# Pacing of the routing-table scatter DMAs, and the waits on their completion semaphores

A Trainium2 kernel in raw Bass, reviewed for correctness before it was run.

## The reference

~~~python
import numpy as np
import jax
import jax.numpy as jnp
def _softmax(x, axis=-1):
    return jax.nn.softmax(x, axis=axis)
def _gelu(x):
    return jax.nn.gelu(x, approximate=True)
def _silu(x):
    return jax.nn.silu(x)
def _sigmoid(x):
    return jax.nn.sigmoid(x)
def _layernorm(x, axis=-1, eps=1e-05):
    m = jnp.mean(x, axis=axis, keepdims=True)
    v = jnp.var(x, axis=axis, keepdims=True)
    return (x - m) / jnp.sqrt(v + eps)
def _scatter_add(tgt, idx, src, axis=0):
    return tgt.at[idx].add(src)
def _segment_sum(src, seg, n):
    return jax.ops.segment_sum(src, seg, n)
kernel_name = 'mk_seq_postln_d1_jaxref_r4_19c1e3'
def setup_inputs(seed: int=0):
    np.random.seed(seed)
    _w = jnp.asarray
    def _L0_attn_setup():
        import jax, jax.numpy as jnp
        import numpy as np
        B, S, H_DIM = (2, 512, 512)
        N_HEADS, D_HEAD = (16, 128)
        key = jax.random.key(seed)
        k1, k2, k3 = jax.random.split(key, 3)
        x = jax.random.normal(k1, (B, S, H_DIM), dtype=jnp.float32)
        w_qkv = jax.random.normal(k2, (H_DIM, 3 * N_HEADS * D_HEAD), dtype=jnp.float32) * 0.02
        w_o = jax.random.normal(k3, (N_HEADS * D_HEAD, H_DIM), dtype=jnp.float32) * 0.02
        return {'x': x, 'w_qkv': w_qkv, 'w_o': w_o}
    _L0_attn_in = _L0_attn_setup()
    def _L0_ffn_setup():
        import math
        import jax, jax.numpy as jnp
        import numpy as np
        from jax import lax
        D = 512
        I = 256
        E = 32
        K = 4
        NG = 8
        TKG = 3
        NSH = 2
        SCALE = 2.5
        CF = 1.25
        B, S = (2, 512)
        def _router(x, router_w, e_bias):
            scores = jax.nn.sigmoid(x @ router_w.T)
            sc = scores + e_bias[None, :]
            T = x.shape[0]
            gs = sc.reshape(T, NG, E // NG)
            group_scores = lax.top_k(gs, 2)[0].sum(-1)
            _, gidx = lax.top_k(group_scores, TKG)
            gmask = jnp.zeros((T, NG), sc.dtype).at[jnp.arange(T)[:, None], gidx].set(1.0)
            smask = jnp.repeat(gmask, E // NG, axis=1)
            masked = jnp.where(smask > 0, sc, 0.0)
            _, topk_idx = lax.top_k(masked, K)
            topk_w = jnp.take_along_axis(scores, topk_idx, axis=1)
            topk_w = topk_w / (topk_w.sum(-1, keepdims=True) + 1e-20)
            topk_w = topk_w * SCALE
            return (topk_idx.astype(jnp.int32), topk_w)
        def _moe_forward(hidden_states, router_w, e_bias, W_gate, W_up, W_down, shared_gate, shared_up, shared_down):
            b, s, d = hidden_states.shape
            T = b * s
            C = int(math.ceil(CF * T / E))
            EC = E * C
            x = hidden_states.reshape(T, d)
            topk_idx, topk_w = _router(x, router_w, e_bias)
            expert_flat = topk_idx.reshape(-1)
            w_flat = topk_w.reshape(-1)
            tok_flat = jnp.repeat(jnp.arange(T, dtype=jnp.int32), K)
            sort_ix = jnp.argsort(expert_flat)
            e_sorted = expert_flat[sort_ix]
            tok_s = tok_flat[sort_ix]
            w_s = w_flat[sort_ix]
            counts = jnp.zeros(E, jnp.int32).at[e_sorted].add(1)
            group_start = jnp.concatenate([jnp.zeros(1, jnp.int32), jnp.cumsum(counts)[:-1].astype(jnp.int32)])
            pos = jnp.arange(T * K, dtype=jnp.int32) - group_start[e_sorted]
            valid = pos < C
            dest = e_sorted * C + jnp.where(valid, pos, 0)
            slots_token = jnp.zeros(EC, jnp.int32).at[dest].add(jnp.where(valid, tok_s, 0))
            slots_w = jnp.zeros(EC, w_s.dtype).at[dest].add(jnp.where(valid, w_s, 0.0))
            Xp = x[slots_token].reshape(E, C, d)
            G = jnp.einsum('ecd,edi->eci', Xp, W_gate)
            U = jnp.einsum('ecd,edi->eci', Xp, W_up)
            Y = jnp.einsum('eci,eid->ecd', jax.nn.silu(G) * U, W_down)
            Yf = Y.reshape(EC, d) * slots_w[:, None]
            out = jnp.zeros((T, d), x.dtype).at[slots_token].add(Yf)
            shared = jax.nn.silu(x @ shared_gate.T) * (x @ shared_up.T) @ shared_down.T
            return (out + shared).reshape(b, s, d)
        key = jax.random.key(seed)
        ks = jax.random.split(key, 8)
        def rn(k, shape, scale=0.02):
            return jax.random.normal(k, shape, jnp.float32) * scale
        return {'hidden_states': jax.random.normal(ks[0], (B, S, D), jnp.float32), 'router_w': rn(ks[1], (E, D)), 'e_bias': jnp.zeros((E,), jnp.float32), 'W_gate': rn(ks[2], (E, D, I)), 'W_up': rn(ks[3], (E, D, I)), 'W_down': rn(ks[4], (E, I, D)), 'shared_gate': rn(ks[5], (I * NSH, D)), 'shared_up': rn(ks[6], (I * NSH, D)), 'shared_down': rn(ks[7], (D, I * NSH))}
    _L0_ffn_in = _L0_ffn_setup()
    _d = {'L0_attn_x': _L0_attn_in['x'], 'L0_attn_w_qkv': _L0_attn_in['w_qkv'], 'L0_attn_w_o': _L0_attn_in['w_o'], 'L0_ffn_router_w': _L0_ffn_in['router_w'], 'L0_ffn_e_bias': _L0_ffn_in['e_bias'], 'L0_ffn_W_gate': _L0_ffn_in['W_gate'], 'L0_ffn_W_up': _L0_ffn_in['W_up'], 'L0_ffn_W_down': _L0_ffn_in['W_down'], 'L0_ffn_shared_gate': _L0_ffn_in['shared_gate'], 'L0_ffn_shared_up': _L0_ffn_in['shared_up'], 'L0_ffn_shared_down': _L0_ffn_in['shared_down']}
    _x0 = _d['L0_attn_x']
    _d['L0_attn_x'] = jax.random.normal(jax.random.fold_in(jax.random.key(seed), 1), (4, 1024, 512), dtype=_x0.dtype)
    del _x0
    return _d
def reference(L0_attn_x, L0_attn_w_qkv, L0_attn_w_o, L0_ffn_router_w, L0_ffn_e_bias, L0_ffn_W_gate, L0_ffn_W_up, L0_ffn_W_down, L0_ffn_shared_gate, L0_ffn_shared_up, L0_ffn_shared_down):
    def _L0_attn_ref(x, w_qkv, w_o):
        import jax, jax.numpy as jnp
        import numpy as np
        B, S, H_DIM = (2, 512, 512)
        N_HEADS, D_HEAD = (16, 128)
        b, s, _ = x.shape
        qkv = jnp.einsum('bsh,hf->bsf', x, w_qkv)
        qkv = qkv.reshape(b, s, 3, N_HEADS, D_HEAD)
        q, k, v = (qkv[:, :, 0], qkv[:, :, 1], qkv[:, :, 2])
        q = q.transpose(0, 2, 1, 3)
        k = k.transpose(0, 2, 1, 3)
        v = v.transpose(0, 2, 1, 3)
        scores = jnp.einsum('bhqd,bhkd->bhqk', q, k) / jnp.sqrt(jnp.float32(D_HEAD))
        probs = jax.nn.softmax(scores, axis=-1)
        values = jnp.einsum('bhqk,bhkd->bhkd', probs, v)
        values = values.transpose(0, 2, 1, 3).reshape(b, s, N_HEADS * D_HEAD)
        out = jnp.einsum('bsf,fh->bsh', values, w_o)
        return out
    def _L0_ffn_ref(hidden_states, router_w, e_bias, W_gate, W_up, W_down, shared_gate, shared_up, shared_down):
        import math
        import jax, jax.numpy as jnp
        import numpy as np
        from jax import lax
        D = 512
        I = 256
        E = 32
        K = 4
        NG = 8
        TKG = 3
        NSH = 2
        SCALE = 2.5
        CF = 1.25
        B, S = (2, 512)
        def _router(x, router_w, e_bias):
            scores = jax.nn.sigmoid(x @ router_w.T)
            sc = scores + e_bias[None, :]
            T = x.shape[0]
            gs = sc.reshape(T, NG, E // NG)
            group_scores = lax.top_k(gs, 2)[0].sum(-1)
            _, gidx = lax.top_k(group_scores, TKG)
            gmask = jnp.zeros((T, NG), sc.dtype).at[jnp.arange(T)[:, None], gidx].set(1.0)
            smask = jnp.repeat(gmask, E // NG, axis=1)
            masked = jnp.where(smask > 0, sc, 0.0)
            _, topk_idx = lax.top_k(masked, K)
            topk_w = jnp.take_along_axis(scores, topk_idx, axis=1)
            topk_w = topk_w / (topk_w.sum(-1, keepdims=True) + 1e-20)
            topk_w = topk_w * SCALE
            return (topk_idx.astype(jnp.int32), topk_w)
        def _moe_forward(hidden_states, router_w, e_bias, W_gate, W_up, W_down, shared_gate, shared_up, shared_down):
            b, s, d = hidden_states.shape
            T = b * s
            C = int(math.ceil(CF * T / E))
            EC = E * C
            x = hidden_states.reshape(T, d)
            topk_idx, topk_w = _router(x, router_w, e_bias)
            expert_flat = topk_idx.reshape(-1)
            w_flat = topk_w.reshape(-1)
            tok_flat = jnp.repeat(jnp.arange(T, dtype=jnp.int32), K)
            sort_ix = jnp.argsort(expert_flat)
            e_sorted = expert_flat[sort_ix]
            tok_s = tok_flat[sort_ix]
            w_s = w_flat[sort_ix]
            counts = jnp.zeros(E, jnp.int32).at[e_sorted].add(1)
            group_start = jnp.concatenate([jnp.zeros(1, jnp.int32), jnp.cumsum(counts)[:-1].astype(jnp.int32)])
            pos = jnp.arange(T * K, dtype=jnp.int32) - group_start[e_sorted]
            valid = pos < C
            dest = e_sorted * C + jnp.where(valid, pos, 0)
            slots_token = jnp.zeros(EC, jnp.int32).at[dest].add(jnp.where(valid, tok_s, 0))
            slots_w = jnp.zeros(EC, w_s.dtype).at[dest].add(jnp.where(valid, w_s, 0.0))
            Xp = x[slots_token].reshape(E, C, d)
            G = jnp.einsum('ecd,edi->eci', Xp, W_gate)
            U = jnp.einsum('ecd,edi->eci', Xp, W_up)
            Y = jnp.einsum('eci,eid->ecd', jax.nn.silu(G) * U, W_down)
            Yf = Y.reshape(EC, d) * slots_w[:, None]
            out = jnp.zeros((T, d), x.dtype).at[slots_token].add(Yf)
            shared = jax.nn.silu(x @ shared_gate.T) * (x @ shared_up.T) @ shared_down.T
            return (out + shared).reshape(b, s, d)
        return _moe_forward(hidden_states, router_w, e_bias, W_gate, W_up, W_down, shared_gate, shared_up, shared_down)
    x = L0_attn_x
    x = _layernorm(x + _L0_attn_ref(x, L0_attn_w_qkv, L0_attn_w_o), axis=-1)
    x = _layernorm(x + _L0_ffn_ref(x, L0_ffn_router_w, L0_ffn_e_bias, L0_ffn_W_gate, L0_ffn_W_up, L0_ffn_W_down, L0_ffn_shared_gate, L0_ffn_shared_up, L0_ffn_shared_down), axis=-1)
    return x
_drawn_inputs = setup_inputs
def setup_inputs(seed=0):
    import zlib
    import numpy as np
    out = dict(_drawn_inputs(seed))
    spreads = {'L0_ffn_e_bias': (0.0, 0.327)}
    factors = {'L0_ffn_router_w': 2.972,
     'L0_ffn_W_gate': 2.773,
     'L0_ffn_W_up': 2.702,
     'L0_ffn_W_down': 2.709}
    for name, (base, spread) in spreads.items():
        noise = np.random.default_rng([zlib.crc32(name.encode()), seed]).standard_normal(out[name].shape)
        drawn = base * np.exp(spread * noise) if base else spread * noise
        out[name] = jnp.asarray(drawn.astype(out[name].dtype))
    for name, factor in factors.items():
        out[name] = (out[name] * factor).astype(out[name].dtype)
    return out
~~~

## The kernel before

This version passed the check below.

Parts that the change does not touch are left out, as marked.

~~~python
from contextlib import ExitStack
import concourse.bass as bass
from concourse import mybir
F32 = mybir.dt.float32
F32R = mybir.dt.float32r
U32 = mybir.dt.uint32
BF16 = mybir.dt.bfloat16
ALU = mybir.AluOpType
ACT = mybir.ActivationFunctionType
AX_X = mybir.AxisListType.X
P = 128
NB = 512
HI, LO = 0, 1
PASSES = ((HI, HI), (HI, LO), (LO, HI))
class Since:
    def __init__(self, eng):
        self.eng = eng
    def wait_ge(self, sem, value):
        if not (isinstance(value, int) and value <= 0):
            self.eng.wait_ge(sem, value)
def attention(nc, norm1, x, xT, w_qkv, w_o, y):
    B, S, D = x.shape
    F = w_o.shape[0]
    DH = 128
    H = F // DH
    M = B * H
    C = D // P
    T = S // P
    HALVES = S // NB
    PAIRS = M // 2
    PB = H // 2
    SCALE = float(DH) ** -0.5
    Q, K, V = range(3)
    G = 3 * HALVES
    assert T == 8 and HALVES == 2 and PB == T and C == 4
    with ExitStack() as ctx:
        def sb(name, shape, dt=F32):
            return ctx.enter_context(nc.sbuf_tensor(name, shape, dt))
        def sem(name):
            return ctx.enter_context(nc.semaphore(name))
# ... lines 41 to 60 left out
        W_AFTER = (0, T // 2 - 1, T - 3)
# ... lines 62 to 65 left out
        p_s = ctx.enter_context(nc.psum_tensor("p_s", [P, 2, S], F32))
        p_g = ctx.enter_context(nc.psum_tensor("p_g", [P, 2, NB], F32))
        p_o = ctx.enter_context(nc.psum_tensor("p_o", [P, 2, NB], F32))
# ... lines 69 to 109 left out
        def _(sp):
# ... lines 111 to 122 left out
            def load_x(k):
                on_sp.wait_ge(act_x, k)
                on_sp.wait_ge(pool_x, k)
                sp.dma_start(x_raw[:, 0], xT_dram[:, bass.ds(k, 1)].rearrange("p o c t -> p (o c) t"))\
                    .then_inc(in_x, 16)
            def pair(b, k, last=False, more_x=True, first=False):
                i = b * PB + k
                for s in range(2):
# ... lines 131 to 164 left out
            with sp.Fori(1, B - 1) as b:
# ... lines 166 to 168 left out
                pair(b, PB - 1)
            pair(B - 1, 0, more_x=False)
            with sp.Fori(1, PB - 1) as k:
                pair(B - 1, k, more_x=False)
            pair(B - 1, PB - 1, last=True, more_x=False)
            on_sp.wait_ge(dve_p, T * M)
            norm1.load(sp, y, 0, 0)
# ... lines 176 to 180 left out
        def pairs(eng, pair):
# ... lines 182 to 185 left out
            with eng.Fori((B - 1) * PB, PAIRS - 1) as i:
                pair(i, more_x=False)
            pair(PAIRS - 1, more_x=False)
        def is_last(i):
            return isinstance(i, int) and i == PAIRS - 1
# ... lines 191 to 195 left out
        def _(pool):
            on_pool = Since(pool)
            def lo_w(m, r):
                on_pool.wait_ge(act_w, 3 * m + r + 1)
                pool.tensor_tensor(w_sb[:, LO, r], w_raw[:, r], rounded(w_sb[:, HI, r]), ALU.subtract)\
                    .then_inc(pool_w, 1)
            def lo_wo(m, r):
                on_pool.wait_ge(act_wo, m + 1)
                pool.tensor_tensor(wo_sb[:, r, LO], wo_raw[:, r], rounded(wo_sb[:, r, HI]), ALU.subtract)\
                    .then_inc(pool_wo, 1)
            def lo_x(k):
                on_pool.wait_ge(act_x, k + 1)
                par, at = x_piece(k)
                for c in range(C):
# ... lines 210 to 523 left out
RSQRT_SEED = 0x5F3759DF
NEWTON = 3
# ... lines 526 to 533 left out
KEPT = []
class Norm1:
    EPS = 1e-5
    def __init__(self, nc, ctx, D):
        self.stack = ExitStack()
        def sb(name, shape, dt=F32):
            return self.stack.enter_context(nc.sbuf_tensor(name, shape, dt))
        def sem(name):
            return self.stack.enter_context(nc.semaphore(name))
# ... lines 543 to 574 left out
class Handover:
    def __init__(self, nc, ctx, E, D, I, C_SLOTS):
        self.c_slots = C_SLOTS
def route_and_share(nc, norm1, ready, y, router_wT, e_bias, gate_T, up_T, down_T, weights, x2, acc, table, C_SLOTS):
    norm1.routing = (y, router_wT, e_bias, (gate_T, up_T, down_T), x2, table)
def experts(nc, ready, weights, x2, acc, C_SLOTS):
    KEPT[-1].experts = (weights, C_SLOTS)
def last_norm(nc, acc, out):
    norm1 = KEPT.pop()
    with norm1.stack:
        after_attention(nc, norm1, acc, out)
def after_attention(nc, norm1, acc, out):
    y, router_wT, e_bias, shared_w, x2, table = norm1.routing
    weights, C_SLOTS = norm1.experts
    N, D = y.shape
    E = router_wT.shape[1]
    I = shared_w[0].shape[1]
    IE = weights[0].shape[2]
    KC, IC, EC = D // P, I // P, IE // P
    TT = NB // P
    TURNS = N // NB
    TOPK, NG, TKG, GE, ROUTED = 4, 8, 3, E // 8, 2.5
    HALF = C_SLOTS // 2
    COLS = 2 * E
    NOBODY = 2.0 * N
    RING = 4
    GU = 2 * KC * IE
    WORDS = GU + EC * D
    assert KC == 4 and IC == 4 and EC == 2 and GE == 4 and TURNS == 8
    EARLY = (0, 2, 4, 6, 7)
    LATE = (1, 3, 5)
    PARTS_OF = {0: 0, 2: 1, 4: 0, 6: 1, 7: 0, 1: 0, 3: 1, 5: 0}
    X2_OF = {0: (0, 0), 2: (1, 0), 4: (0, 1), 6: (1, 1), 1: (2, 0), 3: (2, 1), 5: (2, 2), 7: (2, 3)}
    with ExitStack() as ctx:
        def sb(name, shape, dt=F32):
            return ctx.enter_context(nc.sbuf_tensor(name, shape, dt))
        def ps(name, shape):
            return ctx.enter_context(nc.psum_tensor(name, shape, F32))
        def sem(name):
            return ctx.enter_context(nc.semaphore(name))
# ... lines 615 to 618 left out
        hb = sb("hb", [P, 2, IC, NB], F32R)
        ehb = sb("ehb", [P, 2, 2, EC * C_SLOTS], F32R)
        wd_sb = parts[:, 1].rearrange("p a k t -> p (a k t)")\
            .rearrange("p (q a k d) -> p q a k d", q=2, a=2, k=EC)
# ... lines 623 to 637 left out
        out_rows = [as_rows(arena[:, 0]), as_rows(arena[:, 1]), as_rows(arena[:, 2]), norm1.y[0][:], norm1.x2[0][:],
                    as_rows(arena[:, 4])]
        exT = sb("exT", [P, 2, KC, C_SLOTS])
        esg = sb("esg", [P, 2, EC * C_SLOTS])
        ehf = sb("ehf", [P, 2, EC * C_SLOTS])
        slots = sb("slots", [HALF, 2 * E, 2])
        who = sb("who", [HALF, 2 * E], U32)
# ... lines 645 to 655 left out
        n_shift = sb("n_shift", [P, 2, TT])
        o_scale = sb("o_scale", [P, TURNS, TT])
        o_shift = sb("o_shift", [P, TURNS, TT])
        logit = sb("logit", [P, TT, E])
        prob = sb("prob", [P, TT, E])
# ... lines 661 to 673 left out
        ei = sb("ei", [P, TT, 8], U32)
        hot = sb("hot", [P, TT, TOPK, E])
        chosen = sb("chosen", [P, TT, E], BF16)
        tmp = sb("tmp", [P, TT, TOPK, E])
        wk = sb("wk", [P, TT, TOPK])
        wsum = sb("wsum", [P, TT])
        winv = sb("winv", [P, TT])
        taken = sb("taken", [P, E])
        pos = sb("pos", [P, TT, E])
        pos_k = sb("pos_k", [P, TT, TOPK])
        second = sb("second", [P, TT, TOPK])
        column = sb("column", [P, TT, TOPK])
        slot = sb("slot", [P, 2, TT, TOPK], U32)
        token = sb("token", [P, TT, TOPK])
        entry = sb("entry", [P, 2, TT, TOPK, 2])
        p_t = ps("p_t", [P, 2, NB])
        p_rc = ps("p_rc", [P, 2, NB])
# ... lines 691 to 699 left out
        out_a = [sem(f"out_a{q}") for q in range(3)]
        out_t = [sem(f"out_t{q}") for q in range(2)]
        in_t = sem("in_t")
        act_s, dve_s, pool_s = sem("act_s"), sem("dve_s"), sem("pool_s")
# ... lines 704 to 723 left out
        TURN_ORDER = tuple((c, False) for c in range(TURNS)) + tuple((c, True) for c in LATE)
        SHARE_ORDER = EARLY + LATE
        OUT_ORDER = (0, 2, 1, 4, 6, 3, 7, 5)
        OUT_BUF = {0: 0, 2: 1, 1: 2, 4: 3, 6: 4, 3: 5, 7: 0, 5: 1}
        OUT_USE = {c: 0 if c not in (7, 5) else 1 for c in range(TURNS)}
# ... lines 729 to 744 left out
        def transposed(b):
            return p_t[:, b, 0:2 * C_SLOTS].rearrange("p (k s) -> p k s", k=2)
        def expert_hidden(e, r):
            return p_f[:, e % 2, r, 0:EC * C_SLOTS]
        def tile_t(j):
            return p_t[:, j % 2].rearrange("p (k t) -> p k t", k=KC)
# ... lines 751 to 754 left out
        def _(sp):
            on_sp = Since(sp)
            def load_shared(f):
                for r in range(2):
                    sp.dma_start(s_raw[:, r, :, cols(f)],
                                 shared_w[r].rearrange("(k p) i -> p k i", p=P)[:, :, cols(f)])\
                        .then_inc(in_s[f], 16)
            def load_y(c):
                on_sp.wait_ge(act_ln, TT * (c - 2))
                sp.dma_start(y_buf[c % 2], rows_of(y, c)).then_inc(in_y[c % 2], 16)
            def store_x(c):
                q, k = X2_OF[c]
                if c > 0:
                    on_sp.wait_ge(act_ln, TT * c)
                sp.dma_start(rows_of(x2, c), x2_buf[q]).then_inc(out_x[q], 16)
                if c in LATE:
                    sp.dma_start(rows_of(acc, c), x2_buf[q]).then_inc(out_a[q], 16)
            def store_a(c):
                q, k = X2_OF[c]
                on_sp.wait_ge(dve_a, TT * (share(c) + 1))
                sp.dma_start(rows_of(acc, c), x2_buf[q]).then_inc(out_a[q], 16)
            def load_expert(e):
                before = e - RING
                for r in range(2):
                    on_sp.wait_ge(pe_ef, 2 * before + r + 1)
                    sp.dma_start(gate_up_of(e)[:, r], weights[r][e].rearrange("(k p) i -> p k i", p=P))\
                        .then_inc(in_ew[e % RING][r], 16)
                on_sp.wait_ge(act_wd, before + 1)
                on_sp.wait_ge(dve_wd, before + 1)
                sp.dma_start(down_of(e), weights[2][e].rearrange("(k p) d -> p k d", p=P))\
                    .then_inc(in_ew[e % RING][2], 16)
            sp.dma_start(r_raw[:], router_wT.rearrange("(k p) e -> p k e", p=P)).then_inc(in_r, 16)
            load_shared(0)
            load_y(1)
            load_shared(1)
            load_shared(2)
            load_shared(3)
            sp.dma_start(bias[:], e_bias.partition_broadcast(P)).then_inc(in_b, 16)
            for h in range(2):
                two = slice(2 * h, 2 * h + 2)
                sp.dma_start(s_raw[:, 2, two], shared_w[2].rearrange("(k p) i -> p k i", p=P)[:, two])\
                    .then_inc(in_d[h], 16)
            load_y(2)
            store_x(0)
            sp.wait_ge(pool_c, 4)
            sp.dma_start(table.rearrange("(p n) w -> p n w", p=P), empty[:]).then_inc(out_e, 16)
            store_x(1)
            load_y(3)
            sp.wait_ge(act_s, 7)
            sp.wait_ge(dve_s, 5)
            sp.wait_ge(pool_s, 2)
            load_expert(0)
            load_expert(1)
            for u in EARLY[0:3]:
                store_x(u + 2)
                if u + 4 < TURNS:
                    load_y(u + 4)
                store_x(u + 3)
                if u + 5 < TURNS:
                    load_y(u + 5)
                store_a(u)
            store_a(6)
            sp.wait_ge(out_a[1], 32)
            sp.wait_ge(out_x[1], 32)
            sp.wait_ge(pe_r, 6)
            load_expert(2)
            load_expert(3)
            for q in range(3):
                sp.wait_ge(out_x[q], 16 * (4 if q == 2 else 2))
            for q in range(2):
                sp.wait_ge(out_t[q], 16 * TT * TOPK * (TURNS // 2))
            sp.dma_start(slots[:], table.rearrange("(p n) w -> p n w", p=HALF)).then_inc(in_t, 16)
            store_a(7)
            for e in range(RING, E):
                load_expert(e)
            def load_late(c):
                i = LATE.index(c)
                if i < 2:
                    e = E - RING + i
                    sp.wait_ge(pe_ef, 2 * e + 2)
                    sp.wait_ge(act_wd, e + 1)
                    sp.wait_ge(dve_wd, e + 1)
                else:
                    sp.wait_ge(pe_t, TT * (t_index(LATE[0], True) + 1))
                sp.dma_start(x2_late[i % 2], rows_of(x2, c)).then_inc(in_late[i % 2], 16)
            def load_o(c):
                q = OUT_BUF[c]
                on_sp.wait_ge(out_o[q], 16 * OUT_USE[c])
                sp.dma_start(out_rows[q], rows_of(acc, c)).then_inc(in_o[q], 16)
            def store_o(c, tiles=range(TT)):
                q = OUT_BUF[c]
                i = OUT_ORDER.index(c)
                on_sp.wait_ge(act_o, TT * i + tiles[-1] + 1)
                at = slice(tiles[0], tiles[-1] + 1)
                sp.dma_start(rows_of(out_v, c)[:, at], out_rows[q][:, at]).then_inc(out_o[q], 16)
            load_late(1)
            load_late(3)
            for h in range(2):
                sp.wait_ge(out_ey[h], 16 * E)
            sp.wait_ge(pe_ef, 2 * E)
            sp.wait_ge(act_wd, E)
            sp.wait_ge(dve_wd, E)
            load_o(0)
            load_late(5)
            for c in (2, 1, 4, 6, 3):
                load_o(c)
            store_o(0)
            store_o(2)
            load_o(7)
            load_o(5)
            for c in (1, 4, 6, 3, 7):
                store_o(c)
            store_o(5, range(0, 2))
            store_o(5, range(2, 4))
            for q in range(len(out_rows)):
                sp.wait_ge(out_o[q], {0: 32, 1: 48}.get(q, 16))
        @block.gpsimd
        def _(pool):
            on_pool = Since(pool)
            pool.memset(ident[:], 0.0).then_inc(pool_c, 1)
            pool.wait_ge(pool_c, 1)
            pool.affine_select(out=ident[:], in_=ident[:], compare_op=ALU.not_equal, fill=1.0, base=0,
                               pattern=[[-1, P]], channel_multiplier=1).then_inc(pool_c, 1)
            pool.memset(every[:], 1.0).then_inc(pool_c, 1)
            pool.memset(empty[:], NOBODY).then_inc(pool_c, 1)
            pool.wait_ge(pool_c, 3)
            pool.affine_select(out=before[:], in_=every[:], compare_op=ALU.is_gt, fill=0.0, base=0,
                               pattern=[[1, P]], channel_multiplier=-1).then_inc(pool_c, 1)
            pool.iota(iota_e[:], [[1, E]], base=0, channel_multiplier=0,
                      allow_small_or_imprecise_dtypes=True).then_inc(pool_c, 1)
            pool.iota(iota_g[:], [[1, NG]], base=0, channel_multiplier=0,
                      allow_small_or_imprecise_dtypes=True).then_inc(pool_c, 1)
            pool.iota(token[:], [[P, TT], [0, TOPK]], base=-NB, channel_multiplier=1,
                      allow_small_or_imprecise_dtypes=True).then_inc(pool_c, 1)
            pool.memset(taken[:], 0.0).then_inc(pool_c, 1)
            for h in range(2):
                two = slice(2 * h, 2 * h + 2)
                pool.wait_ge(act_s, 6 + h)
                pool.tensor_tensor(s_sb[:, LO, 2, two], s_raw[:, 2, two], rounded(s_sb[:, HI, 2, two]),
                                   ALU.subtract).then_inc(pool_s, 1)
            pool.wait_ge(out_e, 16)
            for c in range(TURNS):
                on_pool.wait_ge(dve_e, c + 1)
                for j in range(TT):
                    for k in range(TOPK):
                        pool.indirect_dma_start(
                            table, bass.IndirectOffsetOnAxis(slot[:, c % 2, j, k:k + 1], 0),
                            entry[:, c % 2, j, k], None,
                            bounds_check=C_SLOTS * E - 1, oob_is_err=False).then_inc(out_t[c % 2], 16)
            def gather(e):
                on_pool.wait_ge(pe_et, 2 * (e - 1))
                for h in range(2):
                    pool.indirect_dma_start(xg[:, e % 2, h], None, x2,
                                            bass.IndirectOffsetOnAxis(who[:, 2 * e + h:2 * e + h + 1], 0),
                                            bounds_check=N - 1, oob_is_err=False).then_inc(in_ex[e % 2][h], 16)
            def add(e):
                for h in range(2):
                    on_pool.wait_ge(act_ey, 2 * e + h + 1)
                    for g in range(2):
                        on_pool.wait_ge(out_ey[g], 16 * e)
                    pool.indirect_dma_start(acc, bass.IndirectOffsetOnAxis(who[:, 2 * e + h:2 * e + h + 1], 0),
                                            yo[:, e % 2, h], None, bounds_check=N - 1, oob_is_err=False,
                                            compute_op=ALU.add).then_inc(out_ey[h], 16)
            pool.wait_ge(act_ln, TT * 6)
            pool.wait_ge(dve_who, 1)
            for e in range(4):
                gather(e)
            for q in range(3):
                pool.wait_ge(out_a[q], 16 * (4 if q == 2 else 2))
            for e in range(E):
                if e + 4 < E:
                    gather(e + 4)
                add(e)
        @block.scalar
        def _(act):
            on_act = Since(act)
            def hi_shared(f):
                act.wait_ge(in_s[f], 32)
                act.copy(s_sb[:, HI, 0:2, :, cols(f)], s_raw[:, 0:2, :, cols(f)]).then_inc(act_s, 1)
            def hi_shared_down(h):
                two = slice(2 * h, 2 * h + 2)
                act.wait_ge(in_d[h], 16)
                act.copy(s_sb[:, HI, 2, two], s_raw[:, 2, two]).then_inc(act_s, 1)
            def write_x(c):
                q, k = X2_OF[c]
                on_act.wait_ge(dve_st, c)
                on_act.wait_ge(out_x[q], 16 * k)
                on_act.wait_ge(out_a[q], 16 * k)
                if q == 2:
                    on_act.wait_ge(pe_t, TT * (c - 1))
                for j in range(TT):
                    act.activation(x2_buf[q][:, j], y_buf[c % 2][:, j], ACT.Identity,
                                   bias=n_shift[:, c % 2, j:j + 1], scale=n_scale[:, c % 2, j:j + 1])\
                        .then_inc(act_ln, 1)
            def hi_t(c, j, late=False):
                t = t_index(c, late)
                on_act.wait_ge(pe_t, TT * t + j + 1)
                if split(c, late):
                    n = share(c)
                    if j == 0 and c == 3:
                        on_act.wait_ge(pe_ey, 2 * E)
                    elif j == 0:
                        on_act.wait_ge(pe_f, IC * {7: 3, 1: 5}.get(c, n - 1))
                    to = parts[:, PARTS_OF[c], HI, :, cols(j)]
                else:
                    if j == 0:
                        on_act.wait_ge(pe_r, c - 1)
                    to = xT_plain[:, :, cols(j)]
                act.copy(to, tile_t(j)).then_inc(act_t, 1)
            def sigmoid_r(c):
                on_act.wait_ge(dve_m, c)
                if split(c, False):
                    on_act.wait_ge(dve_r, share(c) + 1)
                    act.activation(prob[:], logit[:], ACT.Sigmoid).then_inc(act_r, 1)
                else:
                    on_act.wait_ge(pe_r, c + 1)
                    act.activation(prob[:], p_r[:, :, 0], ACT.Sigmoid).then_inc(act_r, 1)
            def hidden(n, f):
# ... lines 973 to 1102 left out
        def _(dve):
# ... lines 1104 to 1107 left out
            def lo_shared(f):
                dve.wait_ge(act_s, 2 + f)
                tt(s_sb[:, LO, 0:2, :, cols(f)], s_raw[:, 0:2, :, cols(f)], rounded(s_sb[:, HI, 0:2, :, cols(f)]),
                   ALU.subtract).then_inc(dve_s, 1)
            def stats(rows, tiles, scale, shift):
                for j in tiles:
                    link.then(dve.bn_stats(bn[:, j], rows[:, j]))
                link.settle_idle(spare[:])
                for j in tiles:
                    link.then(dve.bn_aggr(mv[:, j], bn[:, j]))
                link.settle()
                at = slice(tiles[0], tiles[-1] + 1)
                ln_rsqrt(dve, link, norm1.EPS, mv[:, at, 1], small[:, 0, at], scale, small[:, 2, at])
                return stt(out=shift, in0=mv[:, at, 0], scalar=-1.0, in1=scale, op0=ALU.mult, op1=ALU.mult)
            def norm(c):
                on_dve.wait_ge(in_y[c % 2], 16 * (c // 2 + 1))
                on_dve.wait_ge(act_ln, TT * (c - 2))
                stats(y_buf[c % 2], range(TT), n_scale[:, c % 2], n_shift[:, c % 2]).then_inc(dve_st, 1)
            def norm_o(c, tiles=range(TT)):
                q = OUT_BUF[c]
                on_dve.wait_ge(in_o[q], 16 * (OUT_USE[c] + 1))
                if c in LATE:
                    on_dve.wait_ge(dve_a, TT * share(c) + tiles[-1] + 1)
                at = slice(tiles[0], tiles[-1] + 1)
                stats(out_rows[q], tiles, o_scale[:, c, at], o_shift[:, c, at]).then_inc(dve_o, 1)
            def lo_t(c, j, late=False):
                on_dve.wait_ge(act_t, TT * t_index(c, late) + j + 1)
                two = parts[:, PARTS_OF[c], :, :, cols(j)]
                tt(two[:, LO], tile_t(j), rounded(two[:, HI]), ALU.subtract).then_inc(dve_t, 1)
            def add_logits(c):
                on_dve.wait_ge(pe_r, c + 1)
                on_dve.wait_ge(act_r, c)
                dve.tensor_reduce(logit[:], p_r.rearrange("p t a e -> p t e a"), AX_X, ALU.add).then_inc(dve_r, 1)
            def choose_groups(c):
                on_dve.wait_ge(act_r, c + 1)
                ro.step(tt(sc[:], prob[:], bias[:].unsqueeze(1).to_broadcast([P, TT, E]), ALU.add))
                quad = sc[:].rearrange("p t (g q i) -> p (t g) q i", q=2, i=2)
                ro.then(tt(pair_hi[:], quad[:, :, :, 0], quad[:, :, :, 1], ALU.max))
                ro.step(tt(pair_lo[:], quad[:, :, :, 0], quad[:, :, :, 1], ALU.min))
                ro.then(tt(top1[:], pair_hi[:, :, 0], pair_hi[:, :, 1], ALU.max))
                ro.then(tt(top2[:], pair_hi[:, :, 0], pair_hi[:, :, 1], ALU.min))
                ro.step(tt(top2b[:], pair_lo[:, :, 0], pair_lo[:, :, 1], ALU.max))
                ro.step(tt(top2[:], top2[:], top2b[:], ALU.max))
                ro.then(tt(gscore[:].rearrange("p t g -> p (t g)"), top1[:], top2[:], ALU.add))
                ro.settle_idle(spare[:])
                for j in range(TT):
                    ro.then(dve.max(g8[:, j], gscore[:, j]))
                ro.settle_idle(spare[:])
                for j in range(TT):
                    ro.then(dve.max_index(gi[:, j], g8[:, j], gscore[:, j]))
                ro.settle()
            def choose_experts(c):
                ro.step(tt(g_hot[:], gi[:, :, 0:TKG].unsqueeze(3).to_broadcast([P, TT, TKG, NG]),
                           iota_g[:].unsqueeze(1).unsqueeze(1).to_broadcast([P, TT, TKG, NG]), ALU.is_equal))
                ro.step(dve.tensor_reduce(g_mask[:], g_hot[:].rearrange("p t k g -> p t g k"), AX_X, ALU.max))
                ro.then(tt(masked[:].rearrange("p t (g i) -> p (t g) i", i=GE),
                           sc[:].rearrange("p t (g i) -> p (t g) i", i=GE),
                           g_mask[:].rearrange("p t g -> p (t g)").unsqueeze(2).to_broadcast([P, TT * NG, GE]),
                           ALU.mult))
                ro.settle_idle(spare[:])
                for j in range(TT):
                    ro.then(dve.max(e8[:, j], masked[:, j]))
                ro.settle_idle(spare[:])
                for j in range(TT):
                    ro.then(dve.max_index(ei[:, j], e8[:, j], masked[:, j]))
                ro.settle()
            def weigh(c):
                par = c % 2
                on_dve.wait_ge(pe_c, c)
                on_dve.wait_ge(out_t[par], 16 * TT * TOPK * (c // 2))
                ro.step(tt(hot[:], ei[:, :, 0:TOPK].unsqueeze(3).to_broadcast([P, TT, TOPK, E]),
                           iota_e[:].unsqueeze(1).unsqueeze(1).to_broadcast([P, TT, TOPK, E]), ALU.is_equal))
                ro.then(dve.tensor_reduce(chosen[:], hot[:].rearrange("p t k e -> p t e k"), AX_X, ALU.max))
                ro.step(tt(tmp[:], hot[:], prob[:].unsqueeze(2).to_broadcast([P, TT, TOPK, E]), ALU.mult))
                ro.step(dve.tensor_reduce(wk[:], tmp[:], AX_X, ALU.add))
                dve.nop().then_inc(dve_m, 1)
                ro.step(dve.tensor_reduce(wsum[:], wk[:], AX_X, ALU.add))
                ro.step(ts(winv[:], wsum[:], 1e-20, None, ALU.add))
                ro.step(dve.reciprocal(wsum[:], winv[:]))
                ro.step(tt(wk[:], wk[:], wsum[:].unsqueeze(2).to_broadcast([P, TT, TOPK]), ALU.mult))
                ro.then(ts(entry[:, par, :, :, 1], wk[:], ROUTED, None, ALU.mult))
                ro.step(ts(token[:], token[:], float(NB), None, ALU.add))
                ro.then(dve.tensor_copy(entry[:, par, :, :, 0], token[:]))
            def place(c):
                par = c % 2
                counts = p_c[:, 0:(TT + 1) * E].rearrange("p (t e) -> p t e", e=E)
                on_dve.wait_ge(pe_c, c + 1)
                ro.step(tt(pos[:], counts[:, 0:TT], taken[:].unsqueeze(1).to_broadcast([P, TT, E]), ALU.add))
                ro.then(tt(taken[:], taken[:], counts[:, TT], ALU.add))
                ro.step(tt(tmp[:], hot[:], pos[:].unsqueeze(2).to_broadcast([P, TT, TOPK, E]), ALU.mult))
                ro.step(dve.tensor_reduce(pos_k[:], tmp[:], AX_X, ALU.add))
                ro.then(ts(second[:], pos_k[:], float(HALF), None, ALU.is_ge))
                ro.step(ts(column[:], ei[:, :, 0:TOPK], 2.0, None, ALU.mult))
                ro.step(stt(out=column[:], in0=second[:], scalar=float(1 - HALF * COLS), in1=column[:],
                            op0=ALU.mult, op1=ALU.add))
                ro.step(stt(out=slot[:, par], in0=pos_k[:], scalar=float(COLS), in1=column[:],
                            op0=ALU.mult, op1=ALU.add))
                dve.nop().then_inc(dve_e, 1)
            def times(n, f):
                on_dve.wait_ge(act_f, IC * n + f + 1)
                on_dve.wait_ge(act_h, IC * n + f - 1)
                tt(hf[:, f % 2], sg[:, f % 2], p_f[:, f % 2, 0], ALU.mult).then_inc(dve_f1, 1)
                on_dve.wait_ge(dve_f1, IC * n + f + 1)
                tt(hf[:, f % 2], hf[:, f % 2], p_f[:, f % 2, 1], ALU.mult).then_inc(dve_f, 1)
            def lo_hidden(n, f):
                on_dve.wait_ge(act_h, IC * n + f + 1)
                tt(hb[:, LO, f], hf[:, f % 2], rounded(hb[:, HI, f]), ALU.subtract).then_inc(dve_h, 1)
            def add_shared(u, j):
                n = share(u)
                on_dve.wait_ge(pe_d, TT * n + j + 1)
                if u in LATE:
                    rows = out_rows[OUT_BUF[u]]
                    on_dve.wait_ge(in_o[OUT_BUF[u]], 16 * (OUT_USE[u] + 1))
                else:
                    q, k = X2_OF[u]
                    rows = x2_buf[q]
                    on_dve.wait_ge(out_x[q], 16 * (k + 1))
                tt(rows[:, j], rows[:, j], p_f[:, j // 2, j % 2], ALU.add).then_inc(dve_a, 1)
            def lo_down(e):
                on_dve.wait_ge(act_wd, e + 1)
                tt(wd_sb[:, e % 2, LO], down_of(e), rounded(wd_sb[:, e % 2, HI]), ALU.subtract).then_inc(dve_wd, 1)
            def times_e(e):
                on_dve.wait_ge(act_ef, e + 1)
                on_dve.wait_ge(act_eh, e - 1)
                tt(ehf[:, e % 2], esg[:, e % 2], expert_hidden(e, 0), ALU.mult).then_inc(dve_ef1, 1)
                on_dve.wait_ge(dve_ef1, e + 1)
                on_dve.wait_ge(pe_ef, 2 * (e + 1))
                tt(ehf[:, e % 2], ehf[:, e % 2], expert_hidden(e, 1), ALU.mult).then_inc(dve_ef, 1)
            def lo_h(e):
                on_dve.wait_ge(act_eh, e + 1)
                tt(ehb[:, e % 2, LO], ehf[:, e % 2], rounded(ehb[:, e % 2, HI]), ALU.subtract).then_inc(dve_eh, 1)
            dve.wait_ge(act_s, 1)
            tt(r_sb[:, :, LO], r_raw[:], rounded(r_sb[:, :, HI]), ALU.subtract).then_inc(dve_s, 1)
            for j in range(TT):
                lo_t(0, j)
            lo_shared(0)
            add_logits(0)
            lo_shared(1)
            norm(1)
# ... lines 1247 to 1362 left out
        def _(pe):
            on_pe = Since(pe)
            def turn(c, j, late=False):
                t = t_index(c, late)
                if late:
# ... lines 1368 to 1370 left out
                else:
                    on_pe.wait_ge(norm1.dve_ln if c == 0 else act_ln, TT * max(c - 1, 0) + j + 1)
                    rows = x2_buf[X2_OF[c][0]]
                if t == TURNS and j < 2:
                    on_pe.wait_ge(act_et, 2 * E - 1 + j)
                elif t > 0 or j >= 2:
# ... lines 1377 to 1384 left out
            def logits(c):
                if c > 0:
                    if split(c - 1, False):
                        on_pe.wait_ge(dve_r, share(c - 1) + 1)
                    else:
                        on_pe.wait_ge(act_r, c)
                if split(c, False):
                    on_pe.wait_ge(dve_t, TT * (share(c) + 1))
                    x = parts[:, PARTS_OF[c]]
                    for j in range(TT):
                        for k in range(KC):
                            pe.matmul(p_r[:, j], x[:, HI, k, cols(j)], r_sb[:, k], start=(k == 0), stop=False)
                            ins = pe.matmul(p_r[:, j, 0], x[:, LO, k, cols(j)], r_sb[:, k, HI], start=False,
                                            stop=(k == KC - 1))
                else:
# ... lines 1400 to 1453 left out
            def transposes(e):
                for h in range(2):
                    on_pe.wait_ge(in_ex[e % 2][h], 16 * (e // 2 + 1))
                for b in range(2):
                    on_pe.wait_ge(act_et, 2 * (e - 1) + b + 1)
                    for k in range(2 * b, 2 * b + 2):
                        for h in range(2):
                            at = (k % 2) * C_SLOTS + h * HALF
                            ins = pe.transpose(p_t[:, b, at:at + HALF], xg[:, e % 2, h, k * P:k * P + P],
                                               ident[0:HALF, 0:HALF])
                    ins.then_inc(pe_et, 1)
            def expert_gate_up(e):
# ... lines 1466 to 1469 left out
                for r in range(2):
                    on_pe.wait_ge(in_ew[e % RING][r], 16 * (e // RING + 1))
                    for ic in range(EC):
                        for k in range(KC):
                            ins = pe.matmul(expert_hidden(e, r)[:, ic * C_SLOTS:(ic + 1) * C_SLOTS],
                                            gate_up_of(e)[:, r, k, cols(ic)], exT[:, e % 2, k],
                                            start=(k == 0), stop=(k == KC - 1))
                    ins.then_inc(pe_ef, 1)
            def expert_down(e):
                on_pe.wait_ge(dve_wd, e + 1)
                on_pe.wait_ge(dve_eh, e + 1)
                for h in range(2):
                    on_pe.wait_ge(act_ey, 2 * (e - 1) + h + 1)
                    for ic in range(EC):
                        at = ic * C_SLOTS + h * HALF
                        for a, b in PASSES:
                            ins = pe.matmul(p_y[0:HALF, h], ehb[:, e % 2, a, at:at + HALF], wd_sb[:, e % 2, b, ic],
# ... lines 1487 to 1533 left out
            down_second()
            on_pe.wait_ge(dve_e, TURNS)
            transposes(0)
            transposes(1)
# ... lines 1538 to 1574 left out
N_EXPERTS_FACTOR = (5, 4)
def build(nc, x, xT, w_qkv, w_o, router_wT, e_bias, w_gate, w_up, w_down, gate_T, up_T, down_T, out):
    B, S, D = x.shape
    N, E = B * S, w_gate.shape[0]
    a, b = N_EXPERTS_FACTOR
    c_slots = -(-a * N // (b * E))
    def scratch(name, shape):
        return nc.dram_tensor(name, shape, F32, kind="Internal").ap()
# ... lines 1583 to 1592 left out
def kernel(**inputs):
# ... lines 1594 to 1596 left out
    from concourse.bass_utils import run_bass_kernel_spmd as _run
    nc = _bacc.Bacc("TRN2", target_bir_lowering=False, num_devices=1)
    given = {k: _np.asarray(v) for k, v in inputs.items()}
    x = given["L0_attn_x"]
# ... lines 1601 to 1615 left out
    for name, a in laid_out.items():
        a = _np.ascontiguousarray(a)
        arrays[f"in_{name}"] = a
        args.append(nc.dram_tensor(f"in_{name}", a.shape, _mybir.dt.from_np(a.dtype), kind="ExternalInput").ap())
    args.append(nc.dram_tensor("out_rows", x.shape, F32, kind="ExternalOutput").ap())
# ... lines 1621 to 1624 left out
~~~

## The change

The kernel scatters one (token, weight) entry per token and choice into the DRAM `table` with 16 indirect DMAs per turn, over 8 turns. The change splits the two completion semaphores by the parity of the choice `k` instead of the turn. It also makes GpSimd wait, before each scatter, until the earlier scatter on the same semaphore has finished, so at most one is in flight per semaphore. The buffer-reuse wait in `weigh` and the final wait before the table is read back are rewritten for the new counts.

~~~diff
--- before.py
+++ after.py
@@ -821,9 +821,9 @@
             load_expert(3)
             for q in range(3):
                 sp.wait_ge(out_x[q], 16 * (4 if q == 2 else 2))
             for q in range(2):
-                sp.wait_ge(out_t[q], 16 * TT * TOPK * (TURNS // 2))
+                sp.wait_ge(out_t[q], 16 * TT * TOPK // 2 * TURNS)
             sp.dma_start(slots[:], table.rearrange("(p n) w -> p n w", p=HALF)).then_inc(in_t, 16)
             store_a(7)
             for e in range(RING, E):
                 load_expert(e)
@@ -896,12 +896,13 @@
             for c in range(TURNS):
                 on_pool.wait_ge(dve_e, c + 1)
                 for j in range(TT):
                     for k in range(TOPK):
+                        on_pool.wait_ge(out_t[k % 2], 16 * ((TT * TOPK * c + TOPK * j + k) // 2))
                         pool.indirect_dma_start(
                             table, bass.IndirectOffsetOnAxis(slot[:, c % 2, j, k:k + 1], 0),
                             entry[:, c % 2, j, k], None,
-                            bounds_check=C_SLOTS * E - 1, oob_is_err=False).then_inc(out_t[c % 2], 16)
+                            bounds_check=C_SLOTS * E - 1, oob_is_err=False).then_inc(out_t[k % 2], 16)
             def gather(e):
                 on_pool.wait_ge(pe_et, 2 * (e - 1))
                 for h in range(2):
                     pool.indirect_dma_start(xg[:, e % 2, h], None, x2,
@@ -1173,9 +1174,10 @@
                 ro.settle()
             def weigh(c):
                 par = c % 2
                 on_dve.wait_ge(pe_c, c)
-                on_dve.wait_ge(out_t[par], 16 * TT * TOPK * (c // 2))
+                for q in range(2):
+                    on_dve.wait_ge(out_t[q], 16 * TT * TOPK // 2 * (c - 1))
                 ro.step(tt(hot[:], ei[:, :, 0:TOPK].unsqueeze(3).to_broadcast([P, TT, TOPK, E]),
                            iota_e[:].unsqueeze(1).unsqueeze(1).to_broadcast([P, TT, TOPK, E]), ALU.is_equal))
                 ro.then(dve.tensor_reduce(chosen[:], hot[:].rearrange("p t k e -> p t e k"), AX_X, ALU.max))
                 ro.step(tt(tmp[:], hot[:], prob[:].unsqueeze(2).to_broadcast([P, TT, TOPK, E]), ALU.mult))
~~~

## The check

The check is the build for the chip, then a run in the instruction-level simulator with its race detector on. The run must end, and the outputs must be finite and agree with the reference within bounds. The ways it can end:

A. it passes
B. a data race: two accesses to the same memory (SBUF, PSUM or DRAM) that nothing orders, a PSUM bank conflict among them
C. a semaphore race: a wait that different increments can meet, or an increment or clear that is not ordered with a wait and can change what the wait sees
D. deadlock or hang: instructions wait on each other for ever, whether the build finds the cycle, the simulator stops, or the run times out
E. NaN or inf turns up in an output or on the way
F. wrong values: finite, but they differ from the reference by more than the check allows
G. a read of memory that was never written or still holds another tile's data, or an access out of bounds
H. the build refuses the kernel: no space, an operand or instruction that the hardware rules do not allow, or a check of the builder such as low-precision accumulation
I. the chip stops the program with an error

## The review, before the run

The constants are `TT = NB // P = 4`, `TOPK = 4` and `TURNS = 8`, so there are 16 scatters per turn and 128 in all. Number them n = 16c + 4j + k. Because 16c + 4j is even, k % 2 equals n % 2, and each semaphore receives every second scatter.

**Pacing wait on GpSimd.** Before scatter n, exactly n // 2 earlier scatters used the same semaphore, for even n and odd n alike. The wait value `16 * ((TT * TOPK * c + TOPK * j + k) // 2)` is therefore exactly the sum of all earlier increments on it.
- n = 0 and n = 1 give 0, which `Since` skips.
- n = 2 waits for 16 on `out_t[0]`, and n = 127 waits for 1008 on `out_t[1]`.
- No wait asks for the increment of the scatter it precedes, so GpSimd cannot block itself.

**Meaning of intermediate values.** A DMA posts its 16 in pieces (the Trainium skill, "DMA: Bandwidth & Descriptors"), so two transfers in flight on one semaphore could meet an intermediate wait early. Here scatter n + 2 is issued only after n has added its full 16. Increments on each semaphore form one chain, and every multiple of 16 names one completed scatter.

**Reuse of `entry` and `slot` on VectorE.** Both are double-buffered by `c % 2`, so `weigh(c)` must wait for turns 0 to c-2. Each turn adds 8 × 16 = 128 to each semaphore.
- `16 * TT * TOPK // 2 * (c - 1)` parses as 128(c-1), which is those c-1 turns, and it is applied to both semaphores.
- c = 0 gives -128 and c = 1 gives 0. `on_dve` skips both, rightly, since neither half has been read yet.
- `place(c)` writes `slot[:, par]` after `weigh(c)` on the same engine, because it reads the `hot` that `weigh` makes. The same wait covers it.

**Least trusted place.** The `weigh(c)` wait can now run while turn c-1 is still incrementing the same two semaphores. The old parity split kept those apart. The first scatter of turn c-1 on each semaphore itself waits for 8(c-1) × 16 = 128(c-1). No increment of turn c-1 can therefore help meet VectorE's 128(c-1), and later increments only raise a value compared with `>=`. The wait is unambiguous.

**Read-back on SP.** `16 * TT * TOPK // 2 * TURNS` is 128 × 8 = 1024. Each semaphore gets 64 × 16 = 1024. The load of `slots` follows every scatter.

**Overlapping writes to `table`.** Only scatters n-1 and n can still overlap. That pair was also unordered before, either within a turn or across adjacent turns on different semaphores, and that version passed. No new unordered pair appears. The fill from `empty` still precedes all scatters through `pool.wait_ge(out_e, 16)`.

**Deadlock.** GpSimd needs `dve_e` ≥ c+1 and its own earlier DMAs. VectorE in `weigh(c)` needs turns up to c-2, whose `dve_e` increments come from `place` calls already behind it. SP issues the `empty` store before it waits for any scatter. The gathers come later in the GpSimd stream, as before. No cycle exists; the pacing only costs time.

**Producer order.** `on_pool.wait_ge(dve_e, c + 1)` still precedes each turn's scatters, so `slot` and `entry` are complete when read.

**Shapes, bounds, numerics.** Index patterns, `bounds_check`, dtypes and values written are unchanged. The loop indices are Python integers, so all wait values are constants. No SBUF or PSUM allocation changes and no semaphore is added.

**Remaining doubt.** An omitted line might use `out_t` with the old per-turn counts. A wait on the final total would still hold, since that stays 1024.

Chances: A 91%, B 2%, C 3%, D 2%, E 0.3%, F 0.7%, G 0.4%, H 0.4%, I 0.2%.

Forecast: A.

## The result

The version passed the check. It also gave the right result on a Trainium2 chip.

## An earlier try

An earlier version of this change failed with a semaphore race:

~~~text
SemaphoreRace: Pool (I-5213) waits for semaphore $172 out_t0 >= 16, which can be met by Pool (I-5207) (incremented it to 16) and also by Pool (I-5210) (incremented it to 32): on hardware the wait may pass after either.
~~~

From that version to this one:

~~~diff
--- before.py
+++ after.py
@@ -592,19 +592,18 @@
     IE = weights[0].shape[2]
     KC, IC, EC = D // P, I // P, IE // P
     TT = NB // P
     TURNS = N // NB
     TOPK, NG, TKG, GE, ROUTED = 4, 8, 3, E // 8, 2.5
     HALF = C_SLOTS // 2
     COLS = 2 * E
     NOBODY = 2.0 * N
     RING = 4
-    AT_ONCE = 2
     GU = 2 * KC * IE
     WORDS = GU + EC * D
     assert KC == 4 and IC == 4 and EC == 2 and GE == 4 and TURNS == 8
     EARLY = (0, 2, 4, 6, 7)
     LATE = (1, 3, 5)
     PARTS_OF = {0: 0, 2: 1, 4: 0, 6: 1, 7: 0, 1: 0, 3: 1, 5: 0}
     X2_OF = {0: (0, 0), 2: (1, 0), 4: (0, 1), 6: (1, 1), 1: (2, 0), 3: (2, 1), 5: (2, 2), 7: (2, 3)}
     with ExitStack() as ctx:
         def sb(name, shape, dt=F32):
@@ -817,19 +816,19 @@
             store_a(6)
             sp.wait_ge(out_a[1], 32)
             sp.wait_ge(out_x[1], 32)
             sp.wait_ge(pe_r, 6)
             load_expert(2)
             load_expert(3)
             for q in range(3):
                 sp.wait_ge(out_x[q], 16 * (4 if q == 2 else 2))
             for q in range(2):
-                sp.wait_ge(out_t[q], 16 * TT * TOPK * (TURNS // 2))
+                sp.wait_ge(out_t[q], 16 * TT * TOPK // 2 * TURNS)
             sp.dma_start(slots[:], table.rearrange("(p n) w -> p n w", p=HALF)).then_inc(in_t, 16)
             store_a(7)
             for e in range(RING, E):
                 load_expert(e)
             def load_late(c):
                 i = LATE.index(c)
                 if i < 2:
                     e = E - RING + i
                     sp.wait_ge(pe_ef, 2 * e + 2)
@@ -892,25 +891,23 @@
                 two = slice(2 * h, 2 * h + 2)
                 pool.wait_ge(act_s, 6 + h)
                 pool.tensor_tensor(s_sb[:, LO, 2, two], s_raw[:, 2, two], rounded(s_sb[:, HI, 2, two]),
                                    ALU.subtract).then_inc(pool_s, 1)
             pool.wait_ge(out_e, 16)
             for c in range(TURNS):
                 on_pool.wait_ge(dve_e, c + 1)
                 for j in range(TT):
                     for k in range(TOPK):
-                        done = TT * TOPK * (c // 2) + TOPK * j + k + 1 - AT_ONCE
-                        if TOPK * j + k >= AT_ONCE:
-                            pool.wait_ge(out_t[c % 2], 16 * done)
+                        on_pool.wait_ge(out_t[k % 2], 16 * ((TT * TOPK * c + TOPK * j + k) // 2))
                         pool.indirect_dma_start(
                             table, bass.IndirectOffsetOnAxis(slot[:, c % 2, j, k:k + 1], 0),
                             entry[:, c % 2, j, k], None,
-                            bounds_check=C_SLOTS * E - 1, oob_is_err=False).then_inc(out_t[c % 2], 16)
+                            bounds_check=C_SLOTS * E - 1, oob_is_err=False).then_inc(out_t[k % 2], 16)
             def gather(e):
                 on_pool.wait_ge(pe_et, 2 * (e - 1))
                 for h in range(2):
                     pool.indirect_dma_start(xg[:, e % 2, h], None, x2,
                                             bass.IndirectOffsetOnAxis(who[:, 2 * e + h:2 * e + h + 1], 0),
                                             bounds_check=N - 1, oob_is_err=False).then_inc(in_ex[e % 2][h], 16)
             def add(e):
                 for h in range(2):
                     on_pool.wait_ge(act_ey, 2 * e + h + 1)
@@ -1172,19 +1169,20 @@
                 for j in range(TT):
                     ro.then(dve.max(e8[:, j], masked[:, j]))
                 ro.settle_idle(spare[:])
                 for j in range(TT):
                     ro.then(dve.max_index(ei[:, j], e8[:, j], masked[:, j]))
                 ro.settle()
             def weigh(c):
                 par = c % 2
                 on_dve.wait_ge(pe_c, c)
-                on_dve.wait_ge(out_t[par], 16 * TT * TOPK * (c // 2))
+                for q in range(2):
+                    on_dve.wait_ge(out_t[q], 16 * TT * TOPK // 2 * (c - 1))
                 ro.step(tt(hot[:], ei[:, :, 0:TOPK].unsqueeze(3).to_broadcast([P, TT, TOPK, E]),
                            iota_e[:].unsqueeze(1).unsqueeze(1).to_broadcast([P, TT, TOPK, E]), ALU.is_equal))
                 ro.then(dve.tensor_reduce(chosen[:], hot[:].rearrange("p t k e -> p t e k"), AX_X, ALU.max))
                 ro.step(tt(tmp[:], hot[:], prob[:].unsqueeze(2).to_broadcast([P, TT, TOPK, E]), ALU.mult))
                 ro.step(dve.tensor_reduce(wk[:], tmp[:], AX_X, ALU.add))
                 dve.nop().then_inc(dve_m, 1)
                 ro.step(dve.tensor_reduce(wsum[:], wk[:], AX_X, ALU.add))
                 ro.step(ts(winv[:], wsum[:], 1e-20, None, ALU.add))
                 ro.step(dve.reciprocal(wsum[:], winv[:]))
~~~

## Which parts matter

Each of these was run through the same check:

- the change without its part at lines 825 to 825 (from `sp.wait_ge(out_t[q], 16 * TT * TOPK * (TURNS // 2))`) of the kernel before: passed the check
- the change without its part at lines 903 to 903 (from `bounds_check=C_SLOTS * E - 1, oob_is_err=False).then_inc(out_t[c % 2],`) of the kernel before: failed with a semaphore race ("SemaphoreRace: Pool (I-5213) waits for semaphore $172 out_t0 >= 16, which can be met by Pool (I-5207) (incremented it to 16) and also by Pool (I-5210) (incremented it to 32): on hardware the wait may pass after either.")
- the change without its part at lines 1177 to 1177 (from `on_dve.wait_ge(out_t[par], 16 * TT * TOPK * (c // 2))`) of the kernel before: passed the check

## Why

Every printed wait on `out_t` has a value that only one set of increments can reach. With `TT = 4`, `TOPK = 4` and `TURNS = 8` there are 128 scatters. Number them n = 16c + 4j + k, so k % 2 equals n % 2.

**Pacing wait and increment must name the same semaphore.** Before scatter n, GpSimd waits on `out_t[k % 2]` for `16 * ((TT * TOPK * c + TOPK * j + k) // 2)`. That is the sum of all n // 2 earlier increments on that semaphore. Scatter n then adds 16 to the same one through `.then_inc(out_t[k % 2], 16)`. At most one scatter per semaphore is in flight, so each multiple of 16 stands for one completed scatter.

The earlier try shows the slip. It kept `.then_inc(out_t[c % 2], 16)` and allowed `AT_ONCE = 2` on one semaphore. Its first paced scatter, at c = 0, j = 0, k = 2, has `done` = 1 and waits for 16. Scatters 0 and 1 were both issued on `out_t[0]` with no wait between them. The tool says the wait "can be met by Pool (I-5207) (incremented it to 16) and also by Pool (I-5210) (incremented it to 32)". Within a turn, two were allowed in flight in both designs; what differs is whether they share a semaphore.

The run that left out only the change of `.then_inc` failed with the same message. With `c % 2`, scatters 0 and 1 again both add to `out_t[0]`, and scatter 2 waits there for 2 // 2 × 16 = 16. By count, scatter 3 would then wait for 16 on `out_t[1]`, which turn 0 never increments. That would be a hang, but the race was what the run reported.

**Reuse of `entry` and `slot`.** `weigh(c)` waits on both semaphores for `16 * TT * TOPK // 2 * (c - 1)` = 128(c-1), which is turns 0 to c-2. The first scatter of turn c-1 on each semaphore itself waits for 128(c-1), so no increment of that turn can help meet the wait.

This rewrite is not needed to pass: the run with the old `16 * TT * TOPK * (c // 2)` passed. Counting shows why.
- At c = 2 the old line waits for 256 on `out_t[0]`, so scatter 30 is done. GpSimd issued scatter 30 after scatter 29's wait, so scatter 27 is done too, which covers all of turn 0.
- At c = 3 it waits for 256 on `out_t[1]`, so scatter 31 is done. The even scatters of turn 1 were already covered by the wait at c = 2.
- The pattern repeats up to c = 7.

At even c from 2 on, the old line also asks for the even scatters of turn c-1. The new form therefore asks for less and allows more overlap.

**Read-back.** `16 * TT * TOPK // 2 * TURNS` and the old `16 * TT * TOPK * (TURNS // 2)` are both 1024. Leaving that part out changed no number, and that run passed.

**Slips, not run.** Adding one to the pacing quotient would make a scatter wait for its own increment, which is a hang. Subtracting one would put two in flight on one semaphore and bring the ambiguity back. Dropping the pacing wait alone would let turn c-1 help meet 128(c-1) in `weigh`.

**Not settled.** No run left out the pacing wait alone, and no timings are shown. The call order of `weigh` and `place` lies in lines left out, and the passes speak for it only indirectly.

## On a chip

This version gave the right result on a Trainium2 chip, but one right run does not prove an ordering for every timing. The Trainium skill, "DMA: Bandwidth & Descriptors", says a DMA posts its 16 in separate steps and that two in flight on one semaphore can fill each other's count; the code's limit of one per semaphore is what closes that.

## The review in hindsight

The forecast of A was right. The deciding step was "Increments on each semaphore form one chain, and every multiple of 16 names one completed scatter". It rests on n % 2 = k % 2 and on the exact value n // 2. That is the property the earlier try lacked.

The check of the `weigh` wait against turn c-1 was also sound: the first scatter of that turn on each semaphore waits for 128(c-1).

The review gave least trust to the new `weigh` wait and rightly found it unambiguous. The run with the old wait passed too, so that rewrite was not needed to pass. The part whose removal failed was the choice of semaphore in `.then_inc(out_t[k % 2], 16)`. The review's remark that the final total "stays 1024" fits the run that kept the old read-back line: the value is 1024 in both forms, so that line changes nothing.

## What to carry to other kernels

When waits on intermediate counts are added to a stream of DMAs, count how many DMAs can be in flight on each semaphore at each wait; more than one makes a wait for only part of their sum ambiguous. To keep two in flight, give each its own semaphore and check that the wait and the increment use the same index. When the index of the increment changes, recount every other wait on that semaphore, including those on other engines.
